# A change to a kernel

A Trainium2 kernel in Tile for eight cores. Each change is traced through the code before it is run; then its result is given, and at the end why.

## The inputs

From the reference program:

~~~python
kernel_name = 'mk_vit_tower_d1_tok_img512_r4_7d5888'
~~~

The reference program's inputs, by name, type and shape, before any split over the cores:

~~~text
x: bfloat16 [64, 3, 64, 64]
L0_tok_W: bfloat16 [128, 768]
L0_tok_b: bfloat16 [128]
L0_attn_Wq: bfloat16 [128, 128]
L0_attn_bq: bfloat16 [128]
L0_attn_Wk: bfloat16 [128, 128]
L0_attn_bk: bfloat16 [128]
L0_attn_Wv: bfloat16 [128, 128]
L0_attn_bv: bfloat16 [128]
L0_attn_Wo: bfloat16 [128, 128]
L0_attn_bo: bfloat16 [128]
L0_ffn_ln_g: bfloat16 [128]
L0_ffn_ln_b: bfloat16 [128]
L0_ffn_w_r: bfloat16 [8, 128]
L0_ffn_b_r: bfloat16 [8]
L0_ffn_W1: bfloat16 [8, 128, 512]
L0_ffn_b1: bfloat16 [8, 512]
L0_ffn_W2: bfloat16 [8, 512, 128]
L0_ffn_b2: bfloat16 [8, 128]
~~~

## The kernel

This version passes the check below.

~~~python
from concourse import mybir
from concourse.libnrt import (
    PhysicalAddress,
    get_dma_mask_from_physical,
    logical_to_physical_core_id,
)
F32 = mybir.dt.float32
BF = mybir.dt.bfloat16
ACT = mybir.ActivationFunctionType
OP = mybir.AluOpType
AX = mybir.AxisListType
SCALE = 1.0 / 128.0**0.5
EPS = 1e-5
def input_shard_spec():
    return {"x": (("core_a", "core_b", "hbm"), None, None, None)}
def kernel(tc, ins, outs):
    nc = tc.nc
    with (
        tc.sbuf_pool(name="sb", bufs=1) as sb,
        tc.psum_pool(name="ps", bufs=1) as ps,
        tc.manual_schedule(),
    ):
        _body(nc, tc, sb, ps, ins, outs[0])
def _body(nc, tc, sb, ps, ins, out):
    def t(shape, name, dt=BF, **kw):
        return sb.tile(shape, dt, name=name, **kw)
    def mm(o, lhsT, rhs, start=False, stop=False):
        nc.tensor.matmul(o, lhsT, rhs, start=start, stop=stop, skip_group_check=True)
    def psum(name, tag, cols=128, dt=F32):
        return ps.tile([128, cols], dt, name=name, tag=f"b{tag}")
    xa = t([96, 2, 512], "xa")
    W = [t([128, 384], f"W{g}") for g in range(2)]
    qkvo = t([128, 4, 128], "qkvo")
    W1 = t([128, 8, 512], "W1")
    W2 = t([128, 8, 4, 128], "W2")
    pad = t([128, 648], "pad")
    pad2 = t([128, 1536], "pad2")
    ident = t([128, 128], "ident")
    cfill = t([128, 128], "cfill")
    cen = t([128, 128], "cen")
    cols = t([128, 2], "cols")
    bk8 = t([128, 128], "bk8")
    nc.gpsimd.dma_start(out=W[1][:], in_=ins["L0_tok_W"][:, 384:768])
    xv = ins["x"][:, :, :, :].flatten().rearrange("(j p f) -> p j f", j=2, p=96)
    for j in range(2):
        nc.sync.dma_start(out=xa[:, j, :], in_=xv[:, j, :])
    nc.sync.dma_start(out=W[0][:], in_=ins["L0_tok_W"][:, 0:384])
    nc.scalar.preload_act_table_set("natural_log_exp_and_others")
    ones = t([128, 128], "ones")
    nc.vector.memset(ones[:], 1.0)
    nc.vector.memset(cfill[:], 1.0 - 1.0 / 128)
    nc.vector.memset(pad[:].bitcast(F32), 0.0)
    navg = t([128, 1], "navg")
    nc.vector.memset(navg[:], -1.0 / 128)
    avg = t([128, 128], "avg")
    nc.vector.memset(avg[:], 1.0 / 128)
    for i, n in ((1, "Wk"), (0, "Wq"), (2, "Wv"), (3, "Wo")):
        nc.sync.dma_start(out=qkvo[:, i, :], in_=ins["L0_attn_" + n][:, :])
    nc.gpsimd.affine_select(
        out=ident[:], in_=ones[:], pattern=[[-1, 128]], base=0, channel_multiplier=1,
        compare_op=OP.is_equal, fill=0.0,
    )
    nc.gpsimd.affine_select(
        out=cen[:], in_=cfill[:], pattern=[[-1, 128]], base=0, channel_multiplier=1,
        compare_op=OP.is_equal, fill=-1.0 / 128,
    )
    nc.gpsimd.dma_start(out=cols[:, 0:1], in_=ins["L0_tok_b"][:, None])
    E1 = t([128, 128], "E1", F32)
    nc.gpsimd.memset(E1[:], EPS / 128)
    Ef = t([128, 2, 128], "Ef", F32)
    nc.gpsimd.memset(Ef[:, 0, :], 1.0)
    nc.gpsimd.memset(Ef[:, 1, :], EPS / (1.0 + EPS))
    mhalf = t([128, 1], "mhalf", F32)
    nc.gpsimd.memset(mhalf[:], -0.5)
    nc.gpsimd.dma_start(out=bk8[:], in_=ins["L0_attn_bk"][None, :].broadcast_to([128, 128]))
    nc.gpsimd.dma_start(out=pad[0:1, 128:256], in_=ins["L0_attn_bq"][None, :])
    nc.gpsimd.dma_start(out=pad[0:1, 256:384], in_=ins["L0_attn_bv"][None, :])
    wkm = t([128, 9, 128], "wkm")
    nc.vector.memset(wkm[:].rearrange("p h d -> p (h d)").bitcast(F32), 0.0)
    perm = t([96, 3, 2, 4, 4], "perm")
    idv = ident[0:96, 0:96].rearrange("p (b c h f) -> p f c b h", b=4, c=3, h=4, f=2)
    for hf in range(2):
        nc.vector.tensor_copy(out=perm[:, :, hf], in_=idv[:, hf])
    permf = perm[:].rearrange("p c f b h -> p (c f b h)")
    Sel = t([128, 8, 8, 16], "Sel")
    nc.vector.tensor_copy(
        out=Sel[:], in_=ident[:].rearrange("p (b j) -> p b j", b=8)[:, :, None, :].broadcast_to([128, 8, 8, 16])
    )
    R = t([128, 8, 128], "R")
    nc.scalar.copy(out=R[:], in_=ident[:, 0:8, None].broadcast_to([128, 8, 128]))
    Lk = t([128, 8, 16], "Lk")
    nc.gpsimd.tensor_tensor(
        out=Lk[:], in0=bk8[:].rearrange("p (h d) -> p h d", h=8),
        in1=ident[:, 0:8, None].broadcast_to([128, 8, 16]), op=OP.mult,
    )
    wkd = wkm[:].rearrange("p h d -> p (h d)").rearrange("p (h d) -> p h d", d=144)[:, :, 0:16]
    nc.gpsimd.tensor_copy(out=wkd, in_=qkvo[:, 1, :].rearrange("p (h d) -> p h d", h=8))
    Zq = t([128, 1152], "Zq")
    nc.gpsimd.memset(Zq[:].bitcast(F32), 0.0)
    nc.gpsimd.memset(pad2[:].bitcast(F32), 0.0)
    def load_W1(k):
        nc.sync.dma_start(
            out=W1[:, 4 * k : 4 * k + 4, :], in_=ins["L0_ffn_W1"][4 * k : 4 * k + 4].rearrange("e d f -> d e f")
        )
    def load_W2(k):
        nc.sync.dma_start(
            out=W2[:, 4 * k : 4 * k + 4, :, :],
            in_=ins["L0_ffn_W2"][4 * k : 4 * k + 4].rearrange("e (p c) d -> p e c d", c=4),
        )
    nc.sync.dma_start(out=pad[0:8, 512:640], in_=ins["L0_ffn_w_r"][:, :])
    nc.sync.dma_start(out=pad[8:9, 512:640], in_=ins["L0_ffn_ln_g"][None, :])
    nc.sync.dma_start(out=pad[9:10, 512:640], in_=ins["L0_ffn_ln_b"][None, :])
    load_W1(0)
    nc.sync.dma_start(out=pad[0:1, 640:648], in_=ins["L0_ffn_b_r"][None, :])
    nc.sync.dma_start(out=cols[:, 1:2], in_=ins["L0_attn_bo"][:, None])
    nc.sync.dma_start(out=pad[0:1, 0:128], in_=ins["L0_tok_b"][None, :])
    nc.sync.dma_start(out=pad[0:1, 384:512], in_=ins["L0_attn_bo"][None, :])
    load_W2(0)
    nc.sync.dma_start(out=pad2[0:8, 0:512], in_=ins["L0_ffn_b1"][:, :])
    nc.sync.dma_start(out=pad2[0:1, 512:1536], in_=ins["L0_ffn_b2"].rearrange("e d -> (e d)")[None, :])
    load_W1(1)
    load_W2(1)
    every = t([128, 4, 256], "every")
    nc.gpsimd.memset(every[:].rearrange("p r d -> p (r d)").bitcast(F32), 0.0)
    xap = t([96, 2, 4, 8, 16], "xap")
    xt = t([128, 6, 2, 2, 16, 2], "xt")
    Wc = t([128, 6, 128], "Wc")
    xTs = [psum("xT0", 1, 512), psum("xT1", 2, 512)]
    Wch = [W[k // 3][:, 128 * (k % 3) : 128 * (k % 3) + 128] for k in range(6)]
    KW = ((0, 3), (3, 4), (4, 6))
    Wcp = [psum(f"Wcp{g}", (3, 5, 4)[g], 128 * (b - a)) for g, (a, b) in enumerate(KW)]
    def centre(g):
        for k in range(*KW[g]):
            o = 128 * (k - KW[g][0])
            mm(Wcp[g][:, o : o + 128], Wch[k], cen[:], start=(o == 0), stop=True)
    def xevac(j, eng):
        for par in range(2):
            eng(
                out=xt[:, :, par, j].rearrange("p k t w -> p w k t"),
                in_=xTs[j][:, 192 * par : 192 * par + 192].rearrange("p (w k t) -> p w k t", w=2, k=6),
            )
    for j in range(2):
        nc.vector.tensor_copy(out=xap[:, j], in_=xa[:, j, :].rearrange("p (r w k) -> p w r k", r=8, w=4))
        for s in range(4):
            wp = 2 * (s % 2) + s // 2
            mm(
                xTs[j][:, 96 * s : 96 * s + 96], xap[:, j, wp].rearrange("p r k -> p (r k)"), permf,
                start=(s == 0), stop=(s == 3),
            )
    centre(0)
    centre(1)
    centre(2)
    xevac(0, nc.scalar.copy)
    xevac(1, nc.vector.tensor_copy)
    for g, eng in enumerate((nc.scalar.copy, nc.scalar.copy, nc.vector.tensor_copy)):
        eng(out=Wc[:, KW[g][0] : KW[g][1], :].rearrange("p k d -> p (k d)"), in_=Wcp[g][:])
    wb = psum("wb", 2, 6)
    for k in range(6):
        mm(wb[:, k : k + 1], Wch[k], navg[:], start=(k == 0), stop=True)
    hcT = psum("hcT", 6)
    mm(hcT[:], cen[:], cols[:, 0:1].broadcast_to([128, 128]), start=True)
    xnat = [xt[:, k].rearrange("p r j t w -> p (j t w) r") for k in range(6)]
    xpos = [xt[:, k].rearrange("p r j t w -> p (r j t w)") for k in range(6)]
    for k in range(6):
        mm(hcT[:], Wc[:, k, :], xnat[k], stop=(k == 5))
    var = psum("var", 7)
    mm(var[:], E1[:], Ef[:, 0, :], start=True)
    WTp = psum("WTp", 5, 768, BF)
    wbs = t([128, 6], "wbs")
    nc.vector.tensor_copy(out=wbs[:], in_=wb[:])
    sq = t([128, 128], "sq")
    nc.scalar.activation(out=sq[:], in_=hcT[:], func=ACT.Square)
    mm(var[:], avg[:], sq[:], stop=True)
    for k in range(6):
        nc.tensor.transpose(WTp[:, 128 * k : 128 * k + 128], Wch[k], ident[:])
    lv = t([128, 128], "lv", F32)
    rb = t([128, 128], "rb", F32)
    nc.scalar.activation(out=lv[:], in_=var[:], func=ACT.Ln)
    nc.scalar.activation(out=rb[:], in_=lv[:], func=ACT.Exp, scale=-0.5)
    Wt = t([128, 6, 128], "Wt")
    nc.vector.tensor_copy(out=Wt[:].rearrange("p k d -> p (k d)"), in_=WTp[:])
    wbB = t([128, 6, 128], "wbB")
    nc.gpsimd.tensor_copy(out=wbB[:], in_=wbs[:, :, None].broadcast_to([128, 6, 128]))
    blocks = t([128, 8, 16], "blocks")
    nc.gpsimd.affine_select(
        out=blocks[:], in_=ones[:].rearrange("p (h j) -> p h j", h=8), pattern=[[-16, 8], [0, 16]],
        base=0, channel_multiplier=1, compare_op=OP.is_ge, fill=0.0,
    )
    nc.gpsimd.affine_select(
        out=blocks[:], in_=blocks[:], pattern=[[16, 8], [0, 16]],
        base=15, channel_multiplier=-1, compare_op=OP.is_ge, fill=0.0,
    )
    blk = blocks[:].rearrange("p h j -> p (h j)")
    hnT = t([128, 128], "hnT")
    nc.vector.tensor_tensor(out=hnT[:], in0=hcT[:], in1=rb[:], op=OP.mult)
    KT = ((0, 64), (64, 96), (96, 128))
    kp = [psum("kp0", 1, 512), psum("kp1", 2, 256), psum("kp2", 0, 256)]
    qp = psum("qp", 5)
    vt = psum("vt", 7)
    for g, (a, b) in enumerate(KT):
        mm(kp[g][:], Lk[:].rearrange("p h d -> p (h d)"), R[:, :, 0 : b - a], start=True)
    mm(qp[:], pad[:, 128:256], ones[:], start=True)
    mm(vt[:], ones[:], pad[:, 256:384], start=True)
    mm(qp[:], qkvo[:, 0, :], hnT[:], stop=True)
    for g, (a, b) in enumerate(KT):
        n = b - a
        for h in range(8):
            mm(kp[g][:, n * h : n * h + n], wkm[:, h, :], hnT[:, a:b], stop=True)
        if g == 1:
            mm(vt[:], hnT[:], qkvo[:, 2, :], stop=True)
    zqv = Zq[:].rearrange("p (b t) -> p b t", t=144)[:, :, 0:16]
    nc.vector.tensor_copy(out=zqv, in_=qp[:].rearrange("p (b t) -> p b t", b=8))
    Kg = [t([128, (b - a) // 16, 8, 16], f"K{g}") for g, (a, b) in enumerate(KT)]
    vs = t([128, 128], "vs")
    def kevac(g, eng):
        eng(
            out=Kg[g][:].rearrange("p b h j -> p h b j"), in_=kp[g][:].rearrange("p (h b j) -> p h b j", h=8, j=16)
        )
    kevac(0, nc.vector.tensor_copy)
    kevac(1, nc.scalar.copy)
    nc.scalar.copy(out=vs[:], in_=vt[:])
    kevac(2, nc.scalar.copy)
    Kb = [(Kg[0][:, b] if b < 4 else Kg[b // 2 - 1][:, b % 2]).rearrange("p h j -> p (h j)") for b in range(8)]
    sC = psum("sC", 6)
    for i, b in enumerate((4, 5, 0, 1, 2, 3, 6, 7)):
        mm(sC[:], Zq[:, 128 * b : 128 * b + 128], Kb[b], start=(i == 0), stop=(i == 7))
    sT = psum("sT", 7)
    for b in range(8):
        mm(sT[:, 16 * b : 16 * b + 16], Kb[b], Zq[:, 144 * b : 144 * b + 16], start=(b == 0))
    vp = [psum("vp0", 3, 512), psum("vp1", 4, 512)]
    for b in range(8):
        mm(
            vp[b // 4][:, (b % 4) * 128 : (b % 4) * 128 + 128], Sel[:, b].rearrange("p h j -> p (h j)"), vs[:],
            start=(b % 4 == 0), stop=True,
        )
    nm = t([128, 8], "nm")
    nc.vector.tensor_reduce(
        out=nm[:], in_=sC[:].rearrange("p (h j) -> p h j", h=8), axis=AX.X, op=OP.max, negate=True
    )
    nmb = t([128, 8, 16], "nmb")
    nc.vector.tensor_copy(out=nmb[:], in_=nm[:, :, None].broadcast_to([128, 8, 16]))
    Vg = [t([128, 4, 128], f"V{g}") for g in range(2)]
    for g in range(2):
        nc.vector.tensor_tensor(
            out=Vg[g][:], in0=vp[g][:].rearrange("p (b d) -> p b d", b=4),
            in1=blk[:, None, :].broadcast_to([128, 4, 128]), op=OP.mult,
        )
    mm(sT[:], nmb[:].rearrange("p h j -> p (h j)"), ident[:], stop=True)
    P = t([128, 128], "P")
    nc.scalar.activation(out=P[:], in_=sT[:], func=ACT.Exp, scale=SCALE)
    x1 = psum("x1", 0)
    mm(x1[:], ones[:], pad[:, 0:128], start=True)
    mm(x1[:], ones[:], pad[:, 384:512])
    for k in range(6):
        mm(x1[:], xpos[k], Wt[:, k, :])
    hT2 = psum("hT2", 2)
    mm(hT2[:], cen[:], cols[:, 0:1].broadcast_to([128, 128]), start=True)
    mm(hT2[:], cen[:], cols[:, 1:2].broadcast_to([128, 128]))
    den = psum("den", 5)
    mm(den[:], blk, P[:], start=True, stop=True)
    for k in range(6):
        mm(hT2[:], Wt[:, k, :], xnat[k])
    at = psum("at", 6)
    for b in range(8):
        mm(at[:, 16 * b : 16 * b + 16], Vg[b // 4][:, b % 4, :], P[:, 16 * b : 16 * b + 16], start=(b == 0), stop=(b == 7))
    gbp = psum("gbp", 7, 128, BF)
    nc.tensor.transpose(gbp[:], pad[:, 512:640], ident[:])
    for k in range(6):
        mm(hT2[:], wbB[:, k, :], xnat[k])
    ld = t([128, 128], "ld", F32)
    rd = t([128, 128], "rd", F32)
    nc.scalar.activation(out=ld[:], in_=den[:], func=ACT.Ln)
    nc.scalar.activation(out=rd[:], in_=ld[:], func=ACT.Exp, scale=-1.0)
    gbt = t([128, 10], "gbt", F32)
    nc.vector.tensor_copy(out=gbt[:], in_=gbp[:, 0:10])
    rs = t([128, 1], "rs", F32)
    nc.vector.tensor_reduce(out=rs[:], in_=qkvo[:, 3, :], axis=AX.X, op=OP.add)
    WoB = t([128, 128], "WoB")
    nc.gpsimd.tensor_scalar(out=WoB[:], in0=ones[:], scalar1=rs[:], scalar2=-1.0 / 128, op0=OP.mult, op1=OP.mult)
    A = t([128, 128], "A")
    nc.vector.tensor_tensor(out=A[:], in0=at[:], in1=rd[:], op=OP.mult)
    mm(hT2[:], qkvo[:, 3, :], A[:])
    mm(hT2[:], WoB[:], A[:], stop=True)
    Ap = t([128, 2, 64], "Ap")
    nc.gpsimd.tensor_copy(out=Ap[:], in_=A[:].rearrange("p (m r) -> p r m", r=2))
    hps = {}
    O = {}
    TAG = (1, 3, 4, 5, 6, 2, 0, 7)
    def bias1(e):
        hps[e] = psum(f"hp{e}", TAG[e], 512)
        for c in range(4):
            mm(hps[e][:, 128 * c : 128 * c + 128], pad2[:, c:512:4], R[:, e, :], start=(c == 0))
    def bias2(e):
        O[e] = psum(f"o{e}", TAG[e])
        mm(O[e][:], ones[:], pad2[:, 512 + 128 * e : 640 + 128 * e], start=True)
    var2 = psum("var2", 7)
    mm(var2[:], E1[:], Ef[:, 1, :], start=True)
    bias1(0)
    sq2 = t([128, 128], "sq2")
    nc.scalar.activation(out=sq2[:], in_=hT2[:], func=ACT.Square)
    mm(var2[:], avg[:], sq2[:], stop=True)
    mm(x1[:], Ap[:].rearrange("p r m -> p (r m)"), qkvo[:, 3, :], stop=True)
    bias1(1)
    bias1(2)
    bias1(3)
    bias1(4)
    lv2 = t([128, 128], "lv2", F32)
    rb2 = t([128, 128], "rb2", F32)
    nc.scalar.activation(out=lv2[:], in_=var2[:], func=ACT.Ln, scale=1.0 + EPS)
    nc.scalar.activation(out=rb2[:], in_=lv2[:], func=ACT.Exp, scale=-0.5)
    nc.scalar.preload_act_table_set("gelu_and_others")
    st = t([128, 6], "st", F32)
    mv = t([128, 2], "mv", F32)
    nc.vector.bn_stats(out=st[:], in_=x1[:])
    nc.vector.bn_aggr(out=mv[:], in_=st[:])
    va = t([128, 1], "va", F32)
    ry = t([128, 1], "ry", F32)
    nc.vector.tensor_scalar(out=va[:], in0=mv[:, 1:2], scalar1=EPS, scalar2=None, op0=OP.add)
    nc.gpsimd.tensor_tensor(out=ry[:], in0=va[:], in1=mhalf[:], op=OP.pow)
    z = t([128, 128], "z", F32)
    nc.vector.tensor_tensor(
        out=z[:].rearrange("p (r m) -> p m r", r=2), in0=hT2[:].rearrange("p (m r) -> p m r", r=2),
        in1=rb2[:].rearrange("p (m r) -> p m r", r=2), op=OP.mult,
    )
    h2 = t([128, 128], "h2")
    nc.vector.tensor_scalar(out=h2[:], in0=z[:], scalar1=gbt[:, 8:9], scalar2=gbt[:, 9:10], op0=OP.mult, op1=OP.add)
    h2f = t([128, 128], "h2f", F32)
    nc.vector.tensor_scalar(out=h2f[:], in0=z[:], scalar1=gbt[:, 8:9], scalar2=gbt[:, 9:10], op0=OP.mult, op1=OP.add)
    ry1 = t([128, 1], "ry1", F32)
    mr = t([128, 1], "mr", F32)
    nc.gpsimd.tensor_scalar(out=ry1[:], in0=ry[:], scalar1=1.0, scalar2=None, op0=OP.add)
    nc.gpsimd.tensor_tensor(out=mr[:], in0=ry[:], in1=mv[:, 0:1], op=OP.mult)
    acc = t([128, 9, 128], "acc", F32)
    nc.vector.tensor_scalar(
        out=acc[:, 0, :], in0=x1[:], scalar1=ry1[:], scalar2=mr[:], op0=OP.mult, op1=OP.subtract
    )
    hids = {}
    def up(e):
        for c in range(4):
            mm(hps[e][:, 128 * c : 128 * c + 128], W1[:, e, c::4], h2[:], stop=True)
    def gelu(e):
        hids[e] = t([128, 4, 128], f"hid{e}")
        nc.scalar.activation(out=hids[e][:].rearrange("p c t -> p (c t)"), in_=hps[e][:], func=ACT.Gelu)
    up(0)
    gelu(0)
    up(1)
    gelu(1)
    lg = psum("lg", 7, 8)
    mm(lg[:], ones[:], pad[:, 640:648], start=True)
    mm(lg[:], h2f[:], gbt[:, 0:8], stop=True)
    up(2)
    lgs = t([128, 8], "lgs", F32)
    nc.vector.tensor_copy(out=lgs[:], in_=lg[:])
    top = t([128, 8], "top", F32)
    nc.vector.max(out=top[:], in_=lgs[:])
    df = t([128, 1], "df", F32)
    nc.vector.tensor_tensor(out=df[:], in0=top[:, 0:1], in1=top[:, 1:2], op=OP.subtract)
    th = t([128, 1], "th", F32)
    nc.scalar.activation(out=th[:], in_=df[:], func=ACT.Tanh, scale=0.5)
    idx = t([128, 8], "idx", mybir.dt.uint32)
    nc.vector.max_index(out=idx[:], in_max=top[:], in_values=lgs[:])
    idxf = t([128, 2], "idxf", F32)
    nc.vector.tensor_copy(out=idxf[:], in_=idx[:, 0:2])
    g2 = t([128, 2], "g2", F32)
    nc.vector.tensor_scalar(out=g2[:, 0:1], in0=th[:], scalar1=0.5, scalar2=0.5, op0=OP.mult, op1=OP.add)
    nc.vector.tensor_scalar(out=g2[:, 1:2], in0=th[:], scalar1=-0.5, scalar2=0.5, op0=OP.mult, op1=OP.add)
    io = t([128, 8], "io", F32)
    nc.gpsimd.iota(io[:], pattern=[[1, 8]], base=0, channel_multiplier=0, allow_small_or_imprecise_dtypes=True)
    gt = t([128, 2, 8], "gt", F32)
    for k in range(2):
        nc.vector.tensor_scalar(
            out=gt[:, k, :], in0=io[:], scalar1=idxf[:, k : k + 1], scalar2=g2[:, k : k + 1],
            op0=OP.is_equal, op1=OP.mult,
        )
    gate = t([128, 8], "gate", F32)
    nc.vector.tensor_tensor(out=gate[:], in0=gt[:, 0, :], in1=gt[:, 1, :], op=OP.add)
    osb = t([128, 128], "osb")
    def down(e):
        bias2(e)
        for c in range(4):
            mm(O[e][:], hids[e][:, c, :], W2[:, e, c, :], stop=True)
        nc.vector.scalar_tensor_tensor(
            out=osb[:] if e == 7 else acc[:, e + 1, :], in0=O[e][:], scalar=gate[:, e : e + 1], in1=acc[:, e, :],
            op0=OP.mult, op1=OP.add,
        )
    gelu(2)
    up(3)
    gelu(3)
    up(4)
    gelu(4)
    bias1(5)
    up(5)
    gelu(5)
    down(0)
    bias1(6)
    up(6)
    gelu(6)
    down(1)
    bias1(7)
    up(7)
    gelu(7)
    for e in range(2, 8):
        down(e)
    with tc.collective(replica_groups=[list(range(8))], shared_outs=[every[:]], sems=1) as cc:
        for arm in tc.SwitchCoreId([mybir.EngineType.Pool], n=128):
            rank = arm.logical % 8
            phys = [
                logical_to_physical_core_id(arm.logical - rank + r, arm.node_id_4, trn_type="TRN2") for r in range(8)
            ]
            assert phys[rank] == arm.pa.phys
            pa = PhysicalAddress.from_phys(phys[0], node_id=arm.node_id_4)
            mask = get_dma_mask_from_physical(phys[rank], phys[0])
            p0 = 64 * (rank % 2)
            for k in range(2):
                cc.remote_dma(
                    every[p0 : p0 + 64, rank // 2, 128 * k : 128 * k + 128], osb[64 * k : 64 * k + 64, :],
                    remote_sem=cc.sems[0], pid=pa.pnc, routing_id=pa.rid, dma_engine_mask=mask,
                )
            if rank == 0:
                total = sum(2 * bin(get_dma_mask_from_physical(p, phys[0])).count("1") for p in phys)
                cc.wait_inc(cc.sems[0], total, acquire=[every[:]])
    ov = out.rearrange("b n d -> (b n d)").rearrange("(r p f) -> p r f", p=128, f=256)
    nc.sync.dma_start(out=ov, in_=every[:])
~~~

## The check

Each version is built for the chip and then run in the instruction-level simulator with its race detector on. The run must end, and the outputs must be finite and agree with the reference within bounds. A version can fail by a data race, a semaphore race, a deadlock, NaN or inf, wrong values, a read of memory that it has not written, or a refusal by the build. The simulator fills memory that was never written with NaN and refuses most reads of bytes that still belong to an earlier tile. Tile gives a tile its slot at its first write; tiles of one tag take their slots in the order in which the code first writes them, while other ready work may be reordered; a deadlock over slots is found when the kernel is built. The race detector takes semaphore waits and drains, with what follows from them, as order. Queue order serves between TensorE's matmuls and transposes, except in the row-tile case below; on another engine it does not order a compute instruction's write after an earlier compute instruction's read, whatever the distance. It also counts as data races, when nothing orders them, two engines on one PSUM bank and 32-partition quadrant, reads included; two matmuls from different row tiles of one tiling mode into one bank and quadrant; and two Pool instructions in which different Q7 cores both read or both write the same 16 partitions, the cores being counted from each operand's start partition. A wait on an engine's compute instruction covers its earlier compute instructions. Most reads of SBUF or PSUM bytes last written under another tensor's name are refused, padding included.

## Change 1, to the kernel above

~~~diff
--- before.py
+++ after.py
@@ -29,12 +29,12 @@
     def psum(name, tag, cols=128, dt=F32):
         return ps.tile([128, cols], dt, name=name, tag=f"b{tag}")
     xa = t([96, 2, 512], "xa")
-    W = [t([128, 384], f"W{g}") for g in range(2)]
+    W = [t([128, 384], f"tokW{g}") for g in range(2)]
     qkvo = t([128, 4, 128], "qkvo")
     W1 = t([128, 8, 512], "W1")
     W2 = t([128, 8, 4, 128], "W2")
     pad = t([128, 648], "pad")
-    pad2 = t([128, 1536], "pad2")
+    pad2 = t([128, 640], "pad2")
     ident = t([128, 128], "ident")
     cfill = t([128, 128], "cfill")
     cen = t([128, 128], "cen")
@@ -117,7 +117,7 @@
     nc.sync.dma_start(out=pad[0:1, 384:512], in_=ins["L0_attn_bo"][None, :])
     load_W2(0)
     nc.sync.dma_start(out=pad2[0:8, 0:512], in_=ins["L0_ffn_b1"][:, :])
-    nc.sync.dma_start(out=pad2[0:1, 512:1536], in_=ins["L0_ffn_b2"].rearrange("e d -> (e d)")[None, :])
+    nc.sync.dma_start(out=pad2[0:8, 512:640], in_=ins["L0_ffn_b2"][:, :])
     load_W1(1)
     load_W2(1)
     every = t([128, 4, 256], "every")
@@ -154,6 +154,8 @@
     xevac(1, nc.vector.tensor_copy)
     for g, eng in enumerate((nc.scalar.copy, nc.scalar.copy, nc.vector.tensor_copy)):
         eng(out=Wc[:, KW[g][0] : KW[g][1], :].rearrange("p k d -> p (k d)"), in_=Wcp[g][:])
+    var = psum("var", 7)
+    mm(var[:], E1[:], Ef[:, 0, :], start=True)
     wb = psum("wb", 2, 6)
     for k in range(6):
         mm(wb[:, k : k + 1], Wch[k], navg[:], start=(k == 0), stop=True)
@@ -163,22 +165,26 @@
     xpos = [xt[:, k].rearrange("p r j t w -> p (r j t w)") for k in range(6)]
     for k in range(6):
         mm(hcT[:], Wc[:, k, :], xnat[k], stop=(k == 5))
-    var = psum("var", 7)
-    mm(var[:], E1[:], Ef[:, 0, :], start=True)
-    WTp = psum("WTp", 5, 768, BF)
+    WTp = psum("WTp", 3, 768, BF)
     wbs = t([128, 6], "wbs")
     nc.vector.tensor_copy(out=wbs[:], in_=wb[:])
+    rs = t([128, 1], "rs", F32)
+    nc.vector.tensor_reduce(out=rs[:], in_=qkvo[:, 3, :], axis=AX.X, op=OP.add)
     sq = t([128, 128], "sq")
     nc.scalar.activation(out=sq[:], in_=hcT[:], func=ACT.Square)
     mm(var[:], avg[:], sq[:], stop=True)
     for k in range(6):
         nc.tensor.transpose(WTp[:, 128 * k : 128 * k + 128], Wch[k], ident[:])
+    gbp = psum("gbp", 4, 128, BF)
+    nc.tensor.transpose(gbp[:], pad[:, 512:640], ident[:])
     lv = t([128, 128], "lv", F32)
     rb = t([128, 128], "rb", F32)
     nc.scalar.activation(out=lv[:], in_=var[:], func=ACT.Ln)
     nc.scalar.activation(out=rb[:], in_=lv[:], func=ACT.Exp, scale=-0.5)
     Wt = t([128, 6, 128], "Wt")
-    nc.vector.tensor_copy(out=Wt[:].rearrange("p k d -> p (k d)"), in_=WTp[:])
+    nc.scalar.copy(out=Wt[:].rearrange("p k d -> p (k d)"), in_=WTp[:])
+    gbt = t([128, 10], "gbt", F32)
+    nc.scalar.copy(out=gbt[:], in_=gbp[:, 0:10])
     wbB = t([128, 6, 128], "wbB")
     nc.gpsimd.tensor_copy(out=wbB[:], in_=wbs[:, :, None].broadcast_to([128, 6, 128]))
     blocks = t([128, 8, 16], "blocks")
@@ -191,10 +197,12 @@
         base=15, channel_multiplier=-1, compare_op=OP.is_ge, fill=0.0,
     )
     blk = blocks[:].rearrange("p h j -> p (h j)")
+    WoB = t([128, 128], "WoB")
+    nc.gpsimd.tensor_scalar(out=WoB[:], in0=ones[:], scalar1=rs[:], scalar2=-1.0 / 128, op0=OP.mult, op1=OP.mult)
     hnT = t([128, 128], "hnT")
     nc.vector.tensor_tensor(out=hnT[:], in0=hcT[:], in1=rb[:], op=OP.mult)
-    KT = ((0, 64), (64, 96), (96, 128))
-    kp = [psum("kp0", 1, 512), psum("kp1", 2, 256), psum("kp2", 0, 256)]
+    KT = ((0, 48), (48, 96), (96, 128))
+    kp = [psum("kp0", 1, 384), psum("kp1", 2, 384), psum("kp2", 0, 256)]
     qp = psum("qp", 5)
     vt = psum("vt", 7)
     for g, (a, b) in enumerate(KT):
@@ -202,11 +210,12 @@
     mm(qp[:], pad[:, 128:256], ones[:], start=True)
     mm(vt[:], ones[:], pad[:, 256:384], start=True)
     mm(qp[:], qkvo[:, 0, :], hnT[:], stop=True)
-    for g, (a, b) in enumerate(KT):
+    for g in (1, 0, 2):
+        a, b = KT[g]
         n = b - a
         for h in range(8):
             mm(kp[g][:, n * h : n * h + n], wkm[:, h, :], hnT[:, a:b], stop=True)
-        if g == 1:
+        if g == 2:
             mm(vt[:], hnT[:], qkvo[:, 2, :], stop=True)
     zqv = Zq[:].rearrange("p (b t) -> p b t", t=144)[:, :, 0:16]
     nc.vector.tensor_copy(out=zqv, in_=qp[:].rearrange("p (b t) -> p b t", b=8))
@@ -218,11 +227,11 @@
         )
     kevac(0, nc.vector.tensor_copy)
     kevac(1, nc.scalar.copy)
+    kevac(2, nc.scalar.copy)
     nc.scalar.copy(out=vs[:], in_=vt[:])
-    kevac(2, nc.scalar.copy)
-    Kb = [(Kg[0][:, b] if b < 4 else Kg[b // 2 - 1][:, b % 2]).rearrange("p h j -> p (h j)") for b in range(8)]
+    Kb = [Kg[b // 3][:, b % 3].rearrange("p h j -> p (h j)") for b in range(8)]
     sC = psum("sC", 6)
-    for i, b in enumerate((4, 5, 0, 1, 2, 3, 6, 7)):
+    for i, b in enumerate((3, 4, 5, 0, 1, 2, 6, 7)):
         mm(sC[:], Zq[:, 128 * b : 128 * b + 128], Kb[b], start=(i == 0), stop=(i == 7))
     sT = psum("sT", 7)
     for b in range(8):
@@ -258,25 +267,19 @@
     mm(hT2[:], cen[:], cols[:, 1:2].broadcast_to([128, 128]))
     den = psum("den", 5)
     mm(den[:], blk, P[:], start=True, stop=True)
+    var2 = psum("var2", 7)
+    mm(var2[:], E1[:], Ef[:, 1, :], start=True)
     for k in range(6):
         mm(hT2[:], Wt[:, k, :], xnat[k])
     at = psum("at", 6)
     for b in range(8):
         mm(at[:, 16 * b : 16 * b + 16], Vg[b // 4][:, b % 4, :], P[:, 16 * b : 16 * b + 16], start=(b == 0), stop=(b == 7))
-    gbp = psum("gbp", 7, 128, BF)
-    nc.tensor.transpose(gbp[:], pad[:, 512:640], ident[:])
     for k in range(6):
         mm(hT2[:], wbB[:, k, :], xnat[k])
     ld = t([128, 128], "ld", F32)
     rd = t([128, 128], "rd", F32)
     nc.scalar.activation(out=ld[:], in_=den[:], func=ACT.Ln)
     nc.scalar.activation(out=rd[:], in_=ld[:], func=ACT.Exp, scale=-1.0)
-    gbt = t([128, 10], "gbt", F32)
-    nc.vector.tensor_copy(out=gbt[:], in_=gbp[:, 0:10])
-    rs = t([128, 1], "rs", F32)
-    nc.vector.tensor_reduce(out=rs[:], in_=qkvo[:, 3, :], axis=AX.X, op=OP.add)
-    WoB = t([128, 128], "WoB")
-    nc.gpsimd.tensor_scalar(out=WoB[:], in0=ones[:], scalar1=rs[:], scalar2=-1.0 / 128, op0=OP.mult, op1=OP.mult)
     A = t([128, 128], "A")
     nc.vector.tensor_tensor(out=A[:], in0=at[:], in1=rd[:], op=OP.mult)
     mm(hT2[:], qkvo[:, 3, :], A[:])
@@ -290,18 +293,12 @@
         hps[e] = psum(f"hp{e}", TAG[e], 512)
         for c in range(4):
             mm(hps[e][:, 128 * c : 128 * c + 128], pad2[:, c:512:4], R[:, e, :], start=(c == 0))
-    def bias2(e):
-        O[e] = psum(f"o{e}", TAG[e])
-        mm(O[e][:], ones[:], pad2[:, 512 + 128 * e : 640 + 128 * e], start=True)
-    var2 = psum("var2", 7)
-    mm(var2[:], E1[:], Ef[:, 1, :], start=True)
-    bias1(0)
     sq2 = t([128, 128], "sq2")
     nc.scalar.activation(out=sq2[:], in_=hT2[:], func=ACT.Square)
+    for e in range(3):
+        bias1(e)
     mm(var2[:], avg[:], sq2[:], stop=True)
     mm(x1[:], Ap[:].rearrange("p r m -> p (r m)"), qkvo[:, 3, :], stop=True)
-    bias1(1)
-    bias1(2)
     bias1(3)
     bias1(4)
     lv2 = t([128, 128], "lv2", F32)
@@ -309,14 +306,12 @@
     nc.scalar.activation(out=lv2[:], in_=var2[:], func=ACT.Ln, scale=1.0 + EPS)
     nc.scalar.activation(out=rb2[:], in_=lv2[:], func=ACT.Exp, scale=-0.5)
     nc.scalar.preload_act_table_set("gelu_and_others")
+    bias1(7)
     st = t([128, 6], "st", F32)
     mv = t([128, 2], "mv", F32)
     nc.vector.bn_stats(out=st[:], in_=x1[:])
-    nc.vector.bn_aggr(out=mv[:], in_=st[:])
-    va = t([128, 1], "va", F32)
-    ry = t([128, 1], "ry", F32)
-    nc.vector.tensor_scalar(out=va[:], in0=mv[:, 1:2], scalar1=EPS, scalar2=None, op0=OP.add)
-    nc.gpsimd.tensor_tensor(out=ry[:], in0=va[:], in1=mhalf[:], op=OP.pow)
+    x1s = t([128, 128], "x1s", F32)
+    nc.vector.tensor_copy(out=x1s[:], in_=x1[:])
     z = t([128, 128], "z", F32)
     nc.vector.tensor_tensor(
         out=z[:].rearrange("p (r m) -> p m r", r=2), in0=hT2[:].rearrange("p (m r) -> p m r", r=2),
@@ -326,14 +321,9 @@
     nc.vector.tensor_scalar(out=h2[:], in0=z[:], scalar1=gbt[:, 8:9], scalar2=gbt[:, 9:10], op0=OP.mult, op1=OP.add)
     h2f = t([128, 128], "h2f", F32)
     nc.vector.tensor_scalar(out=h2f[:], in0=z[:], scalar1=gbt[:, 8:9], scalar2=gbt[:, 9:10], op0=OP.mult, op1=OP.add)
-    ry1 = t([128, 1], "ry1", F32)
-    mr = t([128, 1], "mr", F32)
-    nc.gpsimd.tensor_scalar(out=ry1[:], in0=ry[:], scalar1=1.0, scalar2=None, op0=OP.add)
-    nc.gpsimd.tensor_tensor(out=mr[:], in0=ry[:], in1=mv[:, 0:1], op=OP.mult)
-    acc = t([128, 9, 128], "acc", F32)
-    nc.vector.tensor_scalar(
-        out=acc[:, 0, :], in0=x1[:], scalar1=ry1[:], scalar2=mr[:], op0=OP.mult, op1=OP.subtract
-    )
+    lg = psum("lg", 0, 8)
+    mm(lg[:], ones[:], pad[:, 640:648], start=True)
+    bias1(5)
     hids = {}
     def up(e):
         for c in range(4):
@@ -343,64 +333,99 @@
         nc.scalar.activation(out=hids[e][:].rearrange("p c t -> p (c t)"), in_=hps[e][:], func=ACT.Gelu)
     up(0)
     gelu(0)
+    mm(lg[:], h2f[:], gbt[:, 0:8], stop=True)
     up(1)
-    gelu(1)
-    lg = psum("lg", 7, 8)
-    mm(lg[:], ones[:], pad[:, 640:648], start=True)
-    mm(lg[:], h2f[:], gbt[:, 0:8], stop=True)
-    up(2)
     lgs = t([128, 8], "lgs", F32)
     nc.vector.tensor_copy(out=lgs[:], in_=lg[:])
     top = t([128, 8], "top", F32)
     nc.vector.max(out=top[:], in_=lgs[:])
-    df = t([128, 1], "df", F32)
-    nc.vector.tensor_tensor(out=df[:], in0=top[:, 0:1], in1=top[:, 1:2], op=OP.subtract)
-    th = t([128, 1], "th", F32)
-    nc.scalar.activation(out=th[:], in_=df[:], func=ACT.Tanh, scale=0.5)
+    hs = t([128, 1], "hs", F32)
+    nc.vector.tensor_tensor(out=hs[:], in0=top[:, 0:1], in1=top[:, 1:2], op=OP.add)
     idx = t([128, 8], "idx", mybir.dt.uint32)
     nc.vector.max_index(out=idx[:], in_max=top[:], in_values=lgs[:])
+    hs2 = t([128, 1], "hs2", F32)
+    nc.vector.tensor_scalar(out=hs2[:], in0=hs[:], scalar1=-0.5, scalar2=None, op0=OP.mult)
+    th = t([128, 8], "th", F32)
+    nc.scalar.activation(out=th[:], in_=lgs[:], func=ACT.Tanh, bias=hs2[:])
     idxf = t([128, 2], "idxf", F32)
     nc.vector.tensor_copy(out=idxf[:], in_=idx[:, 0:2])
-    g2 = t([128, 2], "g2", F32)
-    nc.vector.tensor_scalar(out=g2[:, 0:1], in0=th[:], scalar1=0.5, scalar2=0.5, op0=OP.mult, op1=OP.add)
-    nc.vector.tensor_scalar(out=g2[:, 1:2], in0=th[:], scalar1=-0.5, scalar2=0.5, op0=OP.mult, op1=OP.add)
+    mv_ = nc.vector.bn_aggr(out=mv[:], in_=st[:])
     io = t([128, 8], "io", F32)
     nc.gpsimd.iota(io[:], pattern=[[1, 8]], base=0, channel_multiplier=0, allow_small_or_imprecise_dtypes=True)
+    gbf = t([128, 128], "gbf")
+    nc.gpsimd.memset(gbf[:], 0.0)
     gt = t([128, 2, 8], "gt", F32)
     for k in range(2):
         nc.vector.tensor_scalar(
-            out=gt[:, k, :], in0=io[:], scalar1=idxf[:, k : k + 1], scalar2=g2[:, k : k + 1],
-            op0=OP.is_equal, op1=OP.mult,
-        )
+            out=gt[:, k, :], in0=io[:], scalar1=idxf[:, k : k + 1], scalar2=0.5, op0=OP.is_equal, op1=OP.mult
+        )
+    va = t([128, 1], "va", F32)
+    ry = t([128, 1], "ry", F32)
+    nc.vector.tensor_scalar(out=va[:], in0=mv[:, 1:2], scalar1=EPS, scalar2=None, op0=OP.add)
+    nc.gpsimd.tensor_tensor(out=ry[:], in0=va[:], in1=mhalf[:], op=OP.pow)
+    sel = t([128, 8], "sel", F32)
+    nc.vector.tensor_tensor(out=sel[:], in0=gt[:, 0, :], in1=gt[:, 1, :], op=OP.add)
     gate = t([128, 8], "gate", F32)
-    nc.vector.tensor_tensor(out=gate[:], in0=gt[:, 0, :], in1=gt[:, 1, :], op=OP.add)
+    nc.vector.scalar_tensor_tensor(out=gate[:], in0=th[:], scalar=1.0, in1=sel[:], op0=OP.add, op1=OP.mult)
+    nc.gpsimd.tensor_copy(out=gbf[:, 0:8], in_=gate[:])
+    ry1 = t([128, 1], "ry1", F32)
+    mr = t([128, 1], "mr", F32)
+    nc.gpsimd.tensor_scalar(out=ry1[:], in0=ry[:], scalar1=1.0, scalar2=None, op0=OP.add)
+    nc.gpsimd.tensor_tensor(out=mr[:], in0=ry[:], in1=mv[:, 0:1], op=OP.mult)
+    acc = t([128, 9, 128], "acc", F32)
+    res = t([128, 128], "res", F32)
+    nc.gpsimd.tensor_scalar(
+        out=res[:], in0=x1s[:], scalar1=ry1[:], scalar2=mr[:], op0=OP.mult, op1=OP.subtract
+    )
     osb = t([128, 128], "osb")
     def down(e):
-        bias2(e)
+        O[e] = psum(f"o{e}", TAG[e])
         for c in range(4):
-            mm(O[e][:], hids[e][:, c, :], W2[:, e, c, :], stop=True)
+            mm(O[e][:], hids[e][:, c, :], W2[:, e, c, :], start=(c == 0), stop=(c == 3))
+    def gated(e, out, in1):
         nc.vector.scalar_tensor_tensor(
-            out=osb[:] if e == 7 else acc[:, e + 1, :], in0=O[e][:], scalar=gate[:, e : e + 1], in1=acc[:, e, :],
-            op0=OP.mult, op1=OP.add,
-        )
+            out=out, in0=O[e][:], scalar=gate[:, e : e + 1], in1=in1, op0=OP.mult, op1=OP.add
+        )
+    gelu(1)
+    up(2)
     gelu(2)
     up(3)
     gelu(3)
     up(4)
     gelu(4)
-    bias1(5)
+    down(0)
     up(5)
     gelu(5)
-    down(0)
+    down(1)
     bias1(6)
+    up(7)
+    gelu(7)
+    down(2)
     up(6)
     gelu(6)
-    down(1)
-    bias1(7)
-    up(7)
-    gelu(7)
-    for e in range(2, 8):
-        down(e)
+    nc.vector.scalar_tensor_tensor(
+        out=acc[:, 0, :], in0=O[0][:], scalar=gate[:, 0:1], in1=res[:], op0=OP.mult, op1=OP.add
+    )
+    gTp = psum("gTp", 1, 128, BF)
+    nc.tensor.transpose(gTp[:], gbf[:], ident[:])
+    gT = t([128, 128], "gT")
+    down(3)
+    nc.vector.tensor_copy(out=gT[:], in_=gTp[:])
+    b2p = psum("b2p", 1)
+    down(4)
+    mm(b2p[:], gT[:], pad2[:, 512:640], start=True, stop=True)
+    nc.vector.tensor_scalar(out=acc[:, 1, :], in0=O[1][:], scalar1=gate[:, 1:2], scalar2=None, op0=OP.mult)
+    gated(2, acc[:, 2, :], acc[:, 0, :])
+    gated(3, acc[:, 3, :], acc[:, 1, :])
+    down(5)
+    nc.vector.tensor_tensor(out=acc[:, 4, :], in0=b2p[:], in1=acc[:, 2, :], op=OP.add)
+    gated(4, acc[:, 5, :], acc[:, 3, :])
+    down(7)
+    gated(5, acc[:, 6, :], acc[:, 4, :])
+    nc.gpsimd.tensor_tensor(out=acc[:, 7, :], in0=acc[:, 5, :], in1=acc[:, 6, :], op=OP.add)
+    gated(7, acc[:, 8, :], acc[:, 7, :])
+    down(6)
+    gated(6, osb[:], acc[:, 8, :])
     with tc.collective(replica_groups=[list(range(8))], shared_outs=[every[:]], sems=1) as cc:
         for arm in tc.SwitchCoreId([mybir.EngineType.Pool], n=128):
             rank = arm.logical % 8
~~~

### Trace

1. The diff in order.
 - `W{g}` becomes `tokW{g}`; `pad2` shrinks from 1536 to 640 columns, and the `b2` load goes to `pad2[0:8, 512:640]`.
 - `var` (tag b7) moves before `wb`; `WTp` goes from b5 to b3, `gbp` from b7 to b4 and earlier; `rs`, `WoB`, `gbt` move up; `Wt` and `gbt` are evacuated by ScalarE.
 - `KT` becomes 48/48/32 with `kp` widths 384/384/256; the PE group order is 1, 0, 2; `vt`, `vs`, `Kb` and the `sC` order follow.
 - `var2` moves up; `bias2` is dropped; the `bias1` calls move; `lg` goes to b0; `x1s` copies `x1`.
 - Gates come from a [128,8] Tanh with bias `hs2`; `gbf`, `gTp`, `gT` and `b2p` (b1) carry the `b2` term; the residual becomes `res` on Pool; the `acc` chain is rewired; expert 7 precedes expert 6.

2. Names. Before the change `W[1]` and the FFN weight both carried the name "W1". The rename separates them, so `load_W1(0)` no longer shares a slot with the token weight. Does anything read bytes under the old name? `Wch` indexes the Python list `W`, so the reads follow the new tiles. The added 768 bytes per partition are outweighed by the 1792 bytes saved on `pad2`. The other new tiles are small: `x1s` and `res` are 512 bytes each, `gbf` and `gT` 256 each.

3. `pad2`. The memset covers 640 bf16 = 320 F32 words. The DMAs fill [0:8, 0:512] and [0:8, 512:640], which are disjoint columns. `pad2[:, c:512:4]` still takes 128 columns of `b1`, with `R[:, e, :]` choosing row e. Rows 8 to 127 are zero, so a full K=128 product reads written bytes only.

4. PSUM tags, each with bufs=1. Is any tile first written before its predecessor's last read in the code?
 - b0: `kp2` (kevac(2)), `x1`, `lg`, `hp6`, `o6`. The `x1` readers `bn_stats` and the `x1s` copy both precede `mm(lg[:], ones[:], ...)`. The `lgs` copy precedes `bias1(6)`.
 - b1: `xT0`, `kp0`, `hp0`, `o0`, `gTp`, `b2p`. `O[0]` is read into `acc[:, 0, :]` just before the transpose; the `gT` copy precedes the `b2p` matmul.
 - b2: `xT1`, `wb`, `kp1`, `hT2`, `hp5`, `o5`. `z` precedes `bias1(5)`.
 - b3: `Wcp0`, `WTp`, `vp0`, `hp1`, `o1`. The `Wc` copies precede `WTp`, and the `Wt` copy precedes `vp0`.
 - b4: `Wcp2`, `gbp`, `vp1`, `hp2`, `o2`. The `gbt` copy precedes `vp1`.
 - b5: `Wcp1`, `qp`, `den`, `hp3`, `o3`. `ld` precedes `bias1(3)`.
 - b6: `hcT`, `sC`, `at`, `hp4`, `o4`. `A` precedes `bias1(4)`.
 - b7: `var`, `vt`, `sT`, `var2`, `hp7`, `o7`. `P` reads `sT` before `var2` starts, and `lv2` precedes `bias1(7)`.
 Each release comes earlier in program order than the write that needs it.

5. Could the four queues still wait in a ring near the end? PE reaches `gTp` after `up(6)`. It needs `gbf` (Pool, from `gate`) and the release of `O[0]`. The DVE queue finishes `gate`, then `acc[:, 0, :]`, which needs `res`; Pool computes `res` from `ry1`, `mr`, `x1s`, none of which needs a later PE product. Then DVE copies `gT`, PE does `down(4)` and `b2p`. Pool's `acc[:, 7, :]` needs `acc` 5 and 6, both ahead of `gated(7, ...)` on DVE. `down(7)` needs `gelu(7)`, issued before `gelu(6)`. Every edge points backward.

6. Key groups. For g=0, n=48: `R[:, :, 0:48]` gives 8×48 = 384 columns; head h writes [48h, 48h+48), the last being [336, 384). The evacuation reads (h=8, b=3, j=16) = 384 into `K0` [128,3,8,16]. For g=2, n=32, 256 columns, b=2. `Kb[b]` uses b//3: b=2 gives K0[2], b=3 gives K1[0], b=7 gives K2[1]. Widths agree. Each `kp` bank has one `start=True` over its whole tile before the accumulations, so the PE order 1, 0, 2 changes nothing numerically. `sC` keeps start on its first product and visits all eight blocks.

7. Start flags elsewhere. The PSUM page of the Trainium skill states that `first_mm` clears the written-bits of the whole bank in the quadrants written. `down` now starts at c=0 and accumulates three more, alone in its bank. `lg` starts in b0, then `bias1(5)` starts in b2, which is another bank, so the later `h2f` product adds. `var` and `var2`, started early in b7, see no other b7 tile before their `avg` products. `hp7` starts after `var2` is read and keeps its bits until `up(7)`.

8. Gate arithmetic. `hs2` = -(t0+t1)/2, a [128,1] F32 bias. For the top logit, Tanh((t0-t1)/2), and (th+1)·0.5 is the sigmoid of t0-t1; the second logit gives the complement. Elsewhere `sel` is 0 and Tanh is bounded, so the product is a finite zero. This equals the former `g2` pair.

9. The `b2` term. `gbf` is zeroed in full, then columns 0:8 receive gates. `gTp` = gates transposed, bf16 with 128 even-length columns, so the paired 4-byte words are whole. `gT` (K = expert, M = token) against `pad2[:, 512:640]` gives Σ gate·b2 per token. Rows 8 to 127 of both are zero. It replaces the former ungated row added inside `O[e]`, later multiplied by the gate.

10. The chain: acc0 = g0O0+res; acc1 = g1O1; acc2 adds O2; acc3 adds O3; acc4 = acc2+b2p; acc5 adds O4; acc6 adds O5; acc7 = acc5+acc6; acc8 adds O7; `osb` adds O6. All eight experts, the bias and `res` occur once. `res` = x1·(1+ry) - mean·ry, as before.

11. Engine legality. Does Pool touch PSUM? `res` reads `x1s`, and `gbf` and `acc[:, 7, :]` are SBUF, so it does not, as the skill's PSUM page requires. `acc[:, 4, :]` has one PSUM input. ScalarE reads of bf16 `WTp` and `gbp` are permitted there for any dtype.

12. Bank sharing between engines. `hT2` is read by ScalarE (`sq2`) and DVE (`z`), but `z` needs `rb2`, which follows `sq2` through `var2` and `lv2`. `hcT` has the same chain through `rb`. `x1`, `lg`, `gTp`, `b2p` and each `O` have DVE as their only reader, and `gbp` and `WTp` have ScalarE only.

13. Moved reads. `gbp` reads `pad` after its memset and the rows 0:8, 8 and 9 loads, all earlier in the code. `rs` reads `qkvo[:, 3, :]`, loaded near the top, and `WoB` follows `rs`. `mv` is written by `bn_aggr` before `va` and `mr` use it.

14. Weighing. No step leaves an open fault. The riskiest new access is the second and third use of b1 by `gTp` and `b2p`; it is closed by `acc[:, 0, :]` reading `O[0]` before the transpose and by the `gT` copy before `b2p`. The forecast is that the version passes, the residual doubt lying in the many reordered queues.

Verdict before the run: it passes the check (chance of passing: 85 in 100).

### Result

The version passed the check.

## Why change 1 passed

A near version deadlocked:

~~~text
concourse.bass_interp.DeadlockException: Deadlock detected!
Tile gTp_554 (needed by I-555, InstMatmult from kernel.py::407) is waiting for a slot of tag 'b3' of pool 'ps' (bufs=1); all of that tag's slots are held by o1_527.
If the tiles on a line above must be live at the same time, raise bufs= for their tag or give some of them another tag.
Core 0, ins I-558, InstMatmult from kernel.py::28 deadlocked waiting for instruction I-555, InstMatmult from kernel.py::407 to start in instruction I-558
Core 0, ins I-559, InstMatmult from kernel.py::28 deadlocked waiting for instruction I-558, InstMatmult from kernel.py::28 to start in instruction I-559
[cut]
~~~

From that version to this one:

~~~diff
--- before.py
+++ after.py
@@ -404,13 +404,13 @@
     up(6)
     gelu(6)
-    gTp = psum("gTp", 3, 128, BF)
+    nc.vector.scalar_tensor_tensor(
+        out=acc[:, 0, :], in0=O[0][:], scalar=gate[:, 0:1], in1=res[:], op0=OP.mult, op1=OP.add
+    )
+    gTp = psum("gTp", 1, 128, BF)
     nc.tensor.transpose(gTp[:], gbf[:], ident[:])
     gT = t([128, 128], "gT")
     down(3)
-    nc.vector.scalar_tensor_tensor(
-        out=acc[:, 0, :], in0=O[0][:], scalar=gate[:, 0:1], in1=res[:], op0=OP.mult, op1=OP.add
-    )
     nc.vector.tensor_copy(out=gT[:], in_=gTp[:])
-    b2p = psum("b2p", 3)
+    b2p = psum("b2p", 1)
     down(4)
     mm(b2p[:], gT[:], pad2[:, 512:640], start=True, stop=True)
~~~

The riskiest place is the reuse of a one-slot PSUM tag by `gTp` and then `b2p`. With `bufs=1`, a tile gets its slot only after every reader of the previous tile of that tag, and those readers must be able to run without the new tile.

In the near version `gTp` sat on b3, whose holder is expert 1's output (TAG[1] is 3). The only read of `O[1]` is the `acc[:, 1, :]` `tensor_scalar`, written after the copy `out=gT[:], in_=gTp[:]` and after the `b2p` matmul. That read is behind the `gT` copy in the Vector queue, the copy needs the transpose, and the transpose needs the slot. The message says exactly this: `gTp_554` waits for tag 'b3', held by `o1_527`.

Here `gTp` and `b2p` take b1, held by expert 0's output, and its only reader, `out=acc[:, 0, :], in0=O[0][:]`, now stands before the transpose. It needs `gate` and `res`; neither depends on `gTp`. The `gT` copy then frees b1 before the `b2p` matmul. So each wait points backward.

The deciding rule, slots given at first write and released by the readers, comes from the stated rules of the check and the message. The near version's fault was found at build time, so no program reached a chip.

The trace in hindsight. The forecast was right. Steps 4 and 5 decided it: step 4 placed the `O[0]` read before the transpose and the `gT` copy before the `b2p` matmul, and step 5 followed PE, Vector and Pool and found "Every edge points backward". Step 14 named the same tag, b1, as the riskiest place.

Step 10 holds: the code runs two chains, with acc2 taken from acc0 and acc3 from acc1, and acc7 joins them as the step says. Step 14 miscounts when it calls `gTp` and `b2p` the second and third use of b1: in the list of step 4 they are the fifth and sixth tiles of that tag. The argument does not rest on that count. The pass settles the doubt about the reordered queues.

To carry over. When a PSUM tile moves to another one-slot tag under `tc.manual_schedule()`, find every reader of that tag's holder and check that nothing it needs, and nothing ahead of it in its engine's queue, depends on the new tile.
